# A change to a kernel

A Trainium2 kernel in raw Bass. Each change is traced through the code before it is run; then its result is given, and at the end why.

## The inputs

From the reference program:

~~~python
kernel_name = 'mk_xattn_seq_d4_seqx_r4_67b0c2'
~~~

The reference program's inputs, by name, type and shape:

~~~text
x: float32 [32, 128, 1024]
ctx_4096: float32 [32, 128, 1024]
mask_Bx1x4096_ff1: float32 [32, 1, 1024]
L0_xattn_W_in: float32 [384, 128]
L0_xattn_b_in: float32 [384]
L0_xattn_W_out: float32 [128, 128]
L0_xattn_b_out: float32 [128]
L1_xattn_W_in: float32 [384, 128]
L1_xattn_b_in: float32 [384]
L1_xattn_W_out: float32 [128, 128]
L1_xattn_b_out: float32 [128]
L2_xattn_W1: float32 [6, 6]
L2_xattn_g1: float32 [6]
L2_xattn_b1: float32 [6]
L2_xattn_W2: float32 [3, 6]
L2_xattn_g2: float32 [3]
L2_xattn_b2: float32 [3]
L2_xattn_W3: float32 [1, 3]
L2_xattn_g3: float32 [1]
L2_xattn_b3: float32 [1]
L3_xattn_W_in: float32 [384, 128]
L3_xattn_b_in: float32 [384]
L3_xattn_W_out: float32 [128, 128]
L3_xattn_b_out: float32 [128]
~~~

## The kernel

This version passes the check below. Parts that the changes do not touch are left out, as marked.

~~~python
from contextlib import ExitStack
import numpy as np
import concourse.bass as bass
from concourse import mybir
F32 = mybir.dt.float32
BF16 = mybir.dt.bfloat16
U16 = mybir.dt.uint16
ALU = mybir.AluOpType
ACT = mybir.ActivationFunctionType
AX = mybir.AxisListType
N, C, T = 32, 128, 1024
H, DH, CHUNK = 8, 16, 64
NT = T // 128
K, KP = 30, 32
ROUNDS = KP // 8
EPS = 1e-5
TINY = 1e-20
NEG_BIG = -3.0e38
SIGN_SCALE, SIGN_TIE = 2.0 ** 80, 1e-30
LAYERS = 3
BPB = 2
BODY = N // BPB
BPD = 2
BODY_D = N // BPD
PAIRS = T // (2 * CHUNK)
BSTEPS = LAYERS * PAIRS
STEPS = BPB * BSTEPS
PASSES = BPB * LAYERS
TILES = BPB * NT
SPAN = STEPS // TILES
HALF = T // 2
LAG_SUM, LAG_T, LAG_PV, LAG_O, LAG_Y = 1, 3, 4, 5, 6
LAG_BN, LAG_LN, LAG_TOP = 7, 8, 2
PARTS = [("q", 0), ("q", 1), ("k", 0), ("k", 1), ("v", 0), ("v", 1)]
SQUARE_AT, SPLIT_AT, MASK_AT = 5, 17, 20
XX_AT = {8: (0,), 16: (1, 2)}
SPLITS = 5
LINKS = 7
TABLE_LINKS, SELECT_LINKS, TURN_LINKS = 4, 3, 4
LOW_AT, TABLE_AT, HIGH_AT, OWN_AT = 2, 4, 5, 12
LOW_OUT_AT, LOW_IN_AT = 3, 4
HOT_AT, FETCH_AT, SELECT_AT = 6, 8, 10
APART_AT, R2_AT, YX_AT, ABS_AT, RATIO_AT, ANGLE_AT, TURN_AT, SPH_AT = 33, 35, 38, 40, 41, 44, 46, 47
TAIL = SPH_AT + 1
GROUPS = 32
NF = NT * GROUPS
HALF_G = GROUPS // 2 * 24
TOP_PARTS = ("M0 I0 R0 M1", "I1 R1 M2 I2", "R2 M3 I3")
def real(i, r, per):
    return not isinstance(i, int) or 0 <= i * per + r < BODY * per
# ... lines 51 to 57 left out
        part = s % PAIRS - 2
# ... lines 59 to 64 left out
FIRST_USES = [("xx", 0, h) for h in range(3)] + [(what, 0, h) for what, h in PARTS]
def number_uses():
    number = {}
    for name, rel, h in FIRST_USES:
        number[(name, rel, h)] = len(number)
    for i in range(BODY + 1):
        for s in range(STEPS if i < BODY else TAIL):
            for name, rel, h in uses_of_step(i, s):
                per = BPB if name == "xx" else PASSES
                number[(name, i * per + rel, h)] = len(number)
    return number
NUMBER = number_uses()
NUSE = BPB * 3 + PASSES * (len(PARTS) + 2)
assert NUSE % 2 == 0 and len(NUMBER) == BODY * NUSE
def use_parity(i, use):
    name, rel, h = use
    at = (1 if not isinstance(i, int) else i) * (BPB if name == "xx" else PASSES) + rel
    return NUMBER[(name, at, h)] % 2
def use_count(i, use, each):
    name, rel, h = use
    per = BPB if name == "xx" else PASSES
    if isinstance(i, int):
        return NUMBER[(name, i * per + rel, h)] // each + 1
    n = NUMBER[(name, per + rel, h)]
    for j in range(1, BODY - 1):
        assert NUMBER[(name, j * per + rel, h)] == n + (j - 1) * NUSE
    return i * (NUSE // each) + (n // each - NUSE // each + 1)
def at_least(i, count, before):
    return max(count, before) if isinstance(i, int) else count
def flat(ap):
    return ap.rearrange("p a b -> p (a b)")
START = 1
def start_counts(pool, counts):
    for count in counts:
        pool.sem_inc(count, START)
def attention_and_neighbours(nc, dram, keep):
    with ExitStack() as es:
        def sb(name, shape, dt=F32):
            return es.enter_context(nc.sbuf_tensor(name, shape, dt))
        def ps(name, shape, dt=F32):
            return es.enter_context(nc.psum_tensor(name, shape, dt))
        counts = []
        def sem(name):
            counts.append(es.enter_context(nc.semaphore(name)))
            return counts[-1]
# ... lines 110 to 177 left out
        PJ = ps("PJ", [128, 2, 512])
        PD = ps("PD", [128, 512])
        G = ps("G", [128, 512])
        SC = ps("SC", [128, 2, 512])
        PT = ps("PT", [128, 512])
        OP = ps("OP", [128, 2, 128])
# ... lines 184 to 251 left out
        passed = sem("passed")
        CONSTS = [(ident, dram["ident"]), (head_mask, dram["head_mask"]), (pick3, dram["pick3"]), (ones3, dram["ones3"]),
                  (neg3, dram["neg3"]), (half_neg, dram["half_neg"]), (pow_half, dram["pow_half"]), (perm3, dram["perm3"]), (iota_p, dram["iota_p"]), (iota8, dram["iota8"]), (turns, dram["turns"])]
        NCONST = len(CONSTS) + 4 * LAYERS
        def copied(eng, i, use):
            eng.wait_ge(pj_free[use_parity(i, use)], START + use_count(i, use, 2))
        def landed(eng, arrivals, i, u):
            eng.wait_ge(arrivals[u % BPB], START + (i + u // BPB + 1) * 16)
        def all_steps(eng, step):
            for s in range(STEPS):
                step(0, s)
            with eng.Fori(1, BODY - 1) as i:
                for s in range(STEPS):
                    step(i, s)
            for s in range(STEPS):
                step(BODY - 1, s)
            for s in range(TAIL):
                step(BODY, s)
        def place(r):
            return (r // PAIRS) % LAYERS, r // BSTEPS
        def lagging(i, s, at):
            v, rest_of = divmod(s - BSTEPS - at, BSTEPS)
            return v if rest_of == 0 and real(i, v, BPB) else None
        def lagging_tile(i, s, at):
            v, rest_of = divmod(s - BSTEPS - at, BSTEPS)
            if rest_of % SPAN or not real(i, v, BPB):
                return None
            return v, rest_of // SPAN
        def alone(eng):
            eng.sem_inc(passed, 1)
        block = es.enter_context(nc.Block())
        @block.sync
        def _(sp):
            for u in range(BPB):
                sp.wait_ge(zeroed, START)
                sp.dma_start(ctx[:, u, :], dram["ctx"][u]).then_inc(ctx_in[u], 16)
                if u == 0:
                    for tile, src in CONSTS:
                        sp.dma_start(tile[:, :], src).then_inc(consts_in, 16)
                    for j in range(LAYERS):
                        sp.dma_start(w_in[:, j, :], dram["w_in"][j]).then_inc(consts_in, 16)
# ... lines 293 to 297 left out
            def more(i, v):
                return real(i, v + BPB, BPB)
            def step(i, s):
# ... lines 301 to 341 left out
                if v is not None:
# ... lines 343 to 346 left out
                    for c, row in enumerate((0, 2, 1)):
                        for q in range(4):
                            sp.dma_start(own[32 * q:32 * q + 32, c, :, :], mine[row, q:q + 1].broadcast_to([32, NT, GROUPS])).then_inc(own_in, 16)
                v = lagging(i, s, SPH_AT)
                if v is not None:
# ... lines 352 to 358 left out
            def load_low(i, v, t):
                tile = (i * BPB + v) * NT + t
                sp.wait_ge(fetched, at_least(i, START + 2 * (tile - 1), START))
                alone(sp)
                sp.dma_start(low_all[:, t % 2, :], dram["low"][i * BPB + v][t:t + 1].broadcast_to([128, GROUPS * 128])).then_inc(low_in[t % 2], 16)
            all_steps(sp, step)
            sp.wait_ge(sph_out, START + N * 48)
# ... lines 366 to 373 left out
            def claim(i, use):
                pe.wait_ge(pj_free[use_parity(i, use)], START + use_count(i, use, 2) - 1)
                return PJ[:, use_parity(i, use), :]
            def squares(i, ub, h):
                bank = claim(i, ("xx", ub, h))
                landed(pe, ctx_in, i, ub)
                pe.wait_ge(squared, START + i * BPB + ub + 1)
                if h < 2:
                    pe.matmul(bank, half_neg[:, :], sq[:, h * HALF:(h + 1) * HALF], start=True, stop=True).then_inc(pj_ready, 1)
                    return
                for t in range(NT):
                    pe.matmul(bank[:, 8 + 3 * t:11 + 3 * t], ctx[:, ub % BPB, t * 128:(t + 1) * 128], perm3[:, :], start=True, stop=True)
                for t in range(NT):
                    last = pe.matmul(bank[:, t:t + 1], sq[:, t * 128:(t + 1) * 128], half_neg[:, 0:1], start=True, stop=True)
                last.then_inc(pj_ready, 1)
# ... lines 389 to 404 left out
            def fetch(i, v, t, e):
                tile = (i * BPB + v) * NT + t
                pe.wait_ge(hot_ready, START + tile + 1)
                if t == 0 and e == 0:
                    pe.wait_ge(table_ready, START + i * BPB + v + 1)
                pe.wait_ge(picked_ready, START + 2 * tile + e)
                for g in range(GROUPS // 2):
                    col = (e * (GROUPS // 2) + g) * 128
                    for part in range(3):
                        last = pe.matmul(G[:, g * 24:(g + 1) * 24], hot[:, t % 2, col:col + 128], table[:, v % BPB, part, :],
                                         start=(part == 0), stop=(part == 2))
                last.then_inc(fetched, 1)
            def projected(i, r):
                h = (r % PAIRS) // 4
                bank = claim(i, ("y", r // PAIRS, h))
                pe.wait_ge(o_ready, START + i * STEPS + r + 1)
                pe.matmul(bank, w_out[:, (r // PAIRS) % LAYERS, :], o_t[:, (r // 4) % 2, :], start=True, stop=True).then_inc(pj_ready, 1)
# ... lines 422 to 487 left out
        def _(act):
            act.wait_ge(consts_in, START + 16 * NCONST)
            act.wait_ge(zeroed, START + 2)
            def produced(i, use):
                act.wait_ge(pj_ready, START + use_count(i, use, 1))
                return PJ[:, use_parity(i, use), :], pj_free[use_parity(i, use)]
            def square(i, ub, first):
                landed(act, ctx_in, i, ub)
                if not first:
                    act.wait_ge(pj_ready, START + use_count(i, ("xx", ub - 1, 2), 1))
                    act.wait_ge(dist_row_ready, START + i * BPB + ub)
                act.activation(sq[:, :], ctx[:, ub % BPB, :], ACT.Square).then_inc(squared, 1)
            def squares(i, ub, h):
                bank, free = produced(i, ("xx", ub, h))
                if h < 2:
                    act.wait_ge(dist_row_ready, START + i * BPB + ub)
                    act.activation(vrow[:, h * HALF:(h + 1) * HALF], bank, ACT.Identity).then_inc(free, 1)
                    return
                act.activation(xcol[:, ub % BPB, :], bank[:, 0:32], ACT.Identity, scale=2.0).then_inc(free, 1)
                copied(act, i, ("xx", ub, 2))
                act.wait_ge(table_ready, at_least(i, START + i * BPB + ub - 1, START))
                act.activation(pts[:, ub % BPB, :], xcol[:, ub % BPB, 8:32], ACT.Identity, scale=0.5).then_inc(col_ready, 1)
            def projection(i, name, pw, h):
                done = at_least(i, START + i * STEPS + PAIRS * (pw - 1), START)
                if name != "v":
# ... lines 513 to 515 left out
                    dst, n = (q_t, 0) if name == "q" else (k_t, 1)
                    act.activation(dst[:, pw % 2, h * HALF:(h + 1) * HALF], bank, ACT.Identity, bias=b_in[:, pw % LAYERS, n:n + 1]).then_inc(free, 1)
                    return
                act.wait_ge(pv_ready, done)
# ... lines 520 to 525 left out
            def step(i, s):
# ... lines 527 to 549 left out
                if real(i, r, STEPS):
                    act.wait_ge(transposed, START + i * STEPS + r + 1)
                    act.wait_ge(pv_ready, at_least(i, START + i * STEPS + r - 1, START))
                    act.activation(prob_t[:, r % 2, :], PT[:, :], ACT.Identity).then_inc(pt_ready, 1)
                r = s - LAG_PV
                if real(i, r, STEPS):
# ... lines 556 to 561 left out
                if real(i, r, STEPS) and r % PAIRS == PAIRS - 1 and place(r)[0] < 2:
                    jj, uu = place(r)
                    act.wait_ge(rstd_ready, START + i * 2 * BPB + 2 * uu + jj + 1)
                    act.activation(xb[:, uu % BPB, :], y_b[:, jj, :], ACT.Identity, scale=rstd[:, jj, 1:2], bias=rstd[:, jj, 2:3]).then_inc(applied[jj], 1)
                for e in range(2):
                    at = lagging_tile(i, s, FETCH_AT + e)
                    if at is not None:
                        tile = (i * BPB + at[0]) * NT + at[1]
                        act.wait_ge(fetched, START + 2 * tile + e + 1)
                        act.wait_ge(selected, at_least(i, START + tile - 1, START))
                        act.activation(picked[:, at[1] % 2, e * HALF_G:(e + 1) * HALF_G], G[:, 0:HALF_G], ACT.Identity).then_inc(picked_ready, 1)
                v = lagging(i, s, APART_AT + 1)
                if v is not None:
# ... lines 575 to 613 left out
        def _(pool):
# ... lines 615 to 645 left out
            def masked_keys(i, q):
                qw, qp = q // PAIRS, q % PAIRS
                if qp == 0:
                    copied(pool, i, ("k", qw, 0))
                    copied(pool, i, ("k", qw, 1))
                pool.wait_ge(scored, at_least(i, START + i * STEPS + q - 1, START))
                for ch in range(2):
                    t0 = (2 * qp + ch) * CHUNK
                    kk = k_t[:, qw % 2, t0:t0 + CHUNK].unsqueeze(1).to_broadcast([128, 8, CHUNK])
                    hm = head_mask[:, :].unsqueeze(2).to_broadcast([128, 8, CHUNK])
                    last = pool.tensor_tensor(k_bd[:, q % 2, ch, :].rearrange("p (h k) -> p h k", h=8), kk, hm, ALU.mult)
                last.then_inc(kbd_ready, 1)
# ... lines 658 to 700 left out
            def make_table(i, v):
                b = i * BPB + v
                n = 0
                def then(ins):
                    nonlocal n
                    n += 1
                    ins.then_inc(table_step, 1)
                    pool.wait_ge(table_step, START + b * TABLE_LINKS + n)
                    alone(pool)
# ... lines 710 to 716 left out
                then(pool.tensor_tensor(left[:, 1, :], left[:, 0, :], dst[:, 1, :], ALU.subtract))
                pool.tensor_copy(dst[:, 2, :], left[:, 1, :]).then_inc(table_ready, 1)
            def select(i, v, t):
                tile = (i * BPB + v) * NT + t
                n = 0
                def then(ins):
                    nonlocal n
                    n += 1
                    ins.then_inc(select_step, 1)
                    pool.wait_ge(select_step, START + tile * SELECT_LINKS + n)
# ... lines 727 to 800 left out
            def mask_rows(i, ub):
                landed(dve, mask_in, i, ub)
                dve.wait_ge(scored, at_least(i, START + i * STEPS + BSTEPS * (ub - 1), START))
                dve.tensor_scalar(mask_row[:, ub % BPB, :], mask[0:3, ub % BPB, :], 0.0, neg3[:, 0:1], ALU.is_le, ALU.mult).then_inc(mask_row_ready, 1)
# ... lines 805 to 915 left out
            def indices(i, v):
                b = i * BPB + v
                n = 0
                def link(ins):
                    nonlocal n
                    n += 1
                    ins.then_inc(low_step, 1)
                    dve.wait_ge(low_step, START + b * 2 + n)
                    alone(dve)
                here = nbr[:, v % BPB, :, :].rearrange("p t k -> p (t k)")
                dve.tensor_scalar(low_u[:, :], here, 127, None, ALU.bitwise_and)
                link(dve.transpose(nbr_t[:, :], here))
                dve.wait_ge(low_out, START + b * 64)
                dve.tensor_copy(low[:, :, :].rearrange("p t k -> p (t k)"), low_u[:, :]).then_inc(low_ready, 1)
                link(dve.tensor_scalar(high_u[:, :], nbr_t[:, :], 7, None, ALU.logical_shift_right))
                dve.tensor_copy(high[:, :, :], high_u[:, :].unsqueeze(2).to_broadcast([128, NF, 2])).then_inc(high_pair, 1)
            mask_rows(0, 0)
            all_steps(dve, step)
M_ALL = float(N * T * K)
COLS = N * NF
LOADS = 4
PIECES = 8
PIECE = COLS // PIECES
SLOPE = 0.2
SERIAL = ["sum1", "all1", "centred", "squares1", "sum_sq1", "all_sq1", "var1", "pow1", "u1",
# ... lines 941 to 943 left out
def batch_norms(nc, dram, keep):
    S = keep["sph"][:, :, :]
    att = S[:, 1, :].rearrange("p (m k) -> p m k", k=KP)
    with ExitStack() as es:
        def sb(name, shape, dt=F32):
            return es.enter_context(nc.sbuf_tensor(name, shape, dt))
        def ps(name, shape, dt=F32):
            return es.enter_context(nc.psum_tensor(name, shape, dt))
        def sem(name):
            return es.enter_context(nc.semaphore(name))
# ... lines 954 to 960 left out
        part = sb("part", [128, 6, PIECES])
# ... lines 962 to 981 left out
        SUM = ps("SUM", [128, 16])
# ... lines 983 to 994 left out
        def wait(eng, name):
            eng.wait_ge(serial, SERIAL.index(name) + 1)
        def mark(ins):
            ins.then_inc(serial, 1)
        def piece(x):
            return slice(x * PIECE, (x + 1) * PIECE)
        small = [(w1[:, :, :].rearrange("p a b -> p (a b)"), "W1"), (w2[:, :, :].rearrange("p a b -> p (a b)"), "W2"), (w3[:, :], "W3")]
        small += [(gains[n][:, :], f"g{n + 1}") for n in range(3)] + [(shifts[n][:, :], f"b{n + 1}") for n in range(3)]
        NPAR = len(small) + 1
        @block.sync
        def _(sp):
            for c in range(3):
                sp.dma_start(S[:, c, :].rearrange("p (n k) -> p n k", n=N), dram["sph"][c].rearrange("n p k -> p n k")).then_inc(sph_in[c], 16)
            for dst, name in small:
                sp.dma_start(dst, dram[name].broadcast_to([128, dst.shape[1]])).then_inc(par_in, 16)
            sp.dma_start(counted[:, :], dram["counted"]).then_inc(par_in, 16)
            sp.wait_ge(par_in, 16 * NPAR)
        @block.tensor
        def _(pe):
            pe.wait_ge(par_in, 16 * NPAR)
            for before, name, cols in (("sum1", "all1", 3), ("sum_sq1", "all_sq1", 6), ("sum2", "all2", 3), ("sum_sq2", "all_sq2", 3),
                                       ("sum3", "all3", 1), ("sum_sq3", "all_sq3", 1)):
                wait(pe, before)
                mark(pe.matmul(SUM[:, 0:cols], counted[:, :], partial[:, 0:cols], start=True, stop=True))
        @block.gpsimd
        def _(pool):
            pool.memset(minus_half[:, :], -0.5).then_inc(plink, 1)
            pool.wait_ge(plink, 1)
            n = 1
            for name in ("1", "2", "3"):
                wait(pool, "var" + name)
                pool.tensor_scalar(var_eps[:, :], var[:, :], 1.0, EPS, ALU.mult, ALU.add).then_inc(plink, 1)
                n += 1
                pool.wait_ge(plink, n)
                mark(pool.tensor_tensor(inv[:, :], var_eps[:, :], minus_half[:, :], ALU.pow))
        @block.scalar
        def _(act):
            n = 0
            def squares(width, centre=False):
                nonlocal n
                for c in range(width):
                    for x in range(PIECES):
                        mean_c = {"bias": neg_mean[:, c:c + 1]} if centre else {}
                        last = act.activation(junk_a[:, :], S[:, c, piece(x)], ACT.Square, accum_out=part[:, c, x:x + 1], **mean_c)
                        if (c, x) == (width - 1, PIECES - 1):
                            mark(last)
                        else:
                            n += 1
                            last.then_inc(alink, 1)
                            act.wait_ge(alink, n)
# ... lines 1045 to 1048 left out
            for y in range(6 * PIECES):
                x, j = y // 6, y % 6
                act.wait_ge(lrelued, max(y - 1, 0))
                act.activation(u[:, y % 2, :], S[:, 0, piece(x)], ACT.Identity, scale=u1[:, j, 0:1], bias=shifts[0][:, j:j + 1]).then_inc(lin, 1)
            wait(act, "mean2")
            squares(3, centre=True)
            wait(act, "shift2")
            for y in range(3 * PIECES):
                x, o = y // 3, y % 3
                act.wait_ge(lrelued, 6 * PIECES + max(y - 1, 0))
                act.activation(u[:, y % 2, :], S[:, o, piece(x)], ACT.Identity, scale=gain[:, o:o + 1], bias=shift[:, o:o + 1]).then_inc(act_g, 1)
            wait(act, "mean3")
            squares(1, centre=True)
# ... lines 1062 to 1068 left out
            def link(ins):
                nonlocal n
                n += 1
                ins.then_inc(dlink, 1)
                dve.wait_ge(dlink, n)
# ... lines 1074 to 1175 left out
DM_BANKS = 4
QG = NT // 2 * GROUPS
def neighbour_sum(nc, dram, keep):
    with ExitStack() as es:
        def sb(name, shape, dt=F32):
            return es.enter_context(nc.sbuf_tensor(name, shape, dt))
        def ps(name, shape, dt=F32):
            return es.enter_context(nc.psum_tensor(name, shape, dt))
        counts = []
        def sem(name):
            counts.append(es.enter_context(nc.semaphore(name)))
            return counts[-1]
# ... lines 1188 to 1193 left out
        hi_u = sb("hi_u", [128, NT * KP], U16)
        lo2 = sb("lo2", [128, BPD, NT, GROUPS, 2], BF16)
        hi2 = sb("hi2", [128, 2, QG, 2], BF16)
        iota_m = sb("iota_m", [128, 8], BF16)
        at_n = sb("at_n", [128, NT * KP])
        at_t = sb("at_t", [128, NT * KP])
        rest = sb("d_rest", [128, 2, NT * KP])
        at3 = sb("at3", [128, 3, 2, QG, 2], BF16)
        oh_a = sb("d_oh_a", [128, 2, GROUPS, 128], BF16)
        oh_m = sb("oh_m", [128, 2, QG, 8], BF16)
        compact = sb("compact", [128, 2, 3, QG, 8], BF16)
        placed = sb("placed", [128, 2, 4, 3, QG, 8], BF16)
        spare = [keep["sph"][:, c, 8 * HALF:8 * HALF + 4 * T].rearrange("p (w u n) -> p w u n", w=2, u=BPD) for c in (0, 2)]
        x2, y3 = spare[0][:, 0], spare[0][:, 1]
        x2_t, y = spare[1][:, 0].rearrange("p u (t c) -> p u t c", t=NT), spare[1][:, 1]
        dense = [keep["sph"][:, c, 0:8 * HALF].rearrange("p (m n) -> p m n", m=8) for c in (0, 2)]
        stats = sb("d_stats", [128, 2, 6])
        moments = sb("d_moments", [128, 2])
        rstd = sb("d_rstd", [128, 3])
        DM = ps("DM", [128, DM_BANKS, 512])
        XT = ps("XT", [128, 2, 512])
        AG = ps("AG", [128, 2, 512])
        consts_in = sem("d_consts_in")
        x2_in = [sem(f"x2_in{u}") for u in range(BPD)]
        y3_in = [sem(f"y3_in{u}") for u in range(BPD)]
        copied_in = sem("copied_in")
        split = sem("d_split")
        at_ready = sem("d_at_ready")
        at3_ready = sem("at3_ready")
        oh_ready = sem("d_oh_ready")
        cleared = [sem(f"cleared{h}") for h in range(2)]
        oh_m_ready = sem("oh_m_ready")
        compact_ready = sem("compact_ready")
        placed_in = [sem(f"placed_in{h}") for h in range(2)]
        dense_ready = sem("dense_ready")
        dense_copied = sem("dense_copied")
        xt_ready = sem("xt_ready")
        xt_copied = sem("xt_copied")
        summed = sem("summed")
        read_out = sem("read_out")
# ... lines 1234 to 1237 left out
        normed = sem("d_normed")
        out_done = [sem(f"out_done{u}") for u in range(BPD)]
        dstep = sem("d_dstep")
        dve_stats = sem("dve_stats")
        passed = sem("d_passed")
        CONSTS = [(ident[:, :], "ident"), (iota[:, :], "iota_a"), (iota_m[:, :], "iota_m"), (minus_half[:, :], "pow_half")]
        block = es.enter_context(nc.Block())
        def all_batches(eng, body):
            for u in range(BPD):
                body(0, u)
            with eng.Fori(1, BODY_D - 1) as i:
                for u in range(BPD):
                    body(i, u)
            for u in range(BPD):
                body(BODY_D - 1, u)
        def counter(i, u):
            return lambda n, k=0: (i * BPD + u) * n + k
        def is_first(i, u):
            return isinstance(i, int) and i == 0 and u == 0
        def is_last(i, u):
            return isinstance(i, int) and i == BODY_D - 1 and u == BPD - 1
        @block.sync
        def _(sp):
            for dst, name in CONSTS:
                sp.dma_start(dst, dram[name]).then_inc(consts_in, 16)
            for u in range(BPD):
                sp.wait_ge(out_done[u], START)
                sp.dma_start(x2[:, u, :], dram["x2"][u]).then_inc(x2_in[u], 16)
                sp.dma_start(y3[:, u, :], dram["y3"][u]).then_inc(y3_in[u], 16)
            def spread_blocks(i, u, h):
                b = counter(i, u)
                sp.wait_ge(compact_ready, START + b(2, h + 1))
                sp.sem_inc(passed, 1)
                if is_first(i, u):
                    sp.wait_ge(cleared[h], START + 1)
                else:
                    sp.wait_ge(dense_ready, START + b(2 * NT, NT * (h - 1)))
                sp.sem_inc(passed, 1)
                for q in range(4):
                    sp.dma_start(placed[32 * q:32 * q + 32, h, q, :, :, :], compact[32 * q:32 * q + 32, h, :, :, :]).then_inc(placed_in[h], 16)
            def body(i, u):
                b = counter(i, u)
                spread_blocks(i, u, 1)
                if not is_first(i, u):
                    before, slot = counter(i, u - 1), (u - 1) % BPD
                    if not is_last(i, u):
                        sp.wait_ge(xt_ready, START + before(1, 1))
                        sp.sem_inc(passed, 1)
                        sp.wait_ge(xy_ready, START + before(1, 1))
                        sp.sem_inc(passed, 1)
                        sp.dma_start(x2[:, slot, :], dram["x2"][b(1, 1)]).then_inc(x2_in[slot], 16)
                        sp.wait_ge(read_out, START + before(2, 2))
                        sp.sem_inc(passed, 1)
                        sp.dma_start(y3[:, slot, :], dram["y3"][b(1, 1)]).then_inc(y3_in[slot], 16)
                    sp.wait_ge(normed, START + before(1, 1))
                    sp.sem_inc(passed, 1)
                    sp.dma_start(dram["out"][before(1)], y[:, slot, :]).then_inc(out_done[slot], 16)
                if not is_last(i, u):
                    spread_blocks(i, u + 1, 0)
            spread_blocks(0, 0, 0)
            all_batches(sp, body)
            sp.wait_ge(normed, START + N)
            sp.dma_start(dram["out"][N - 1], y[:, BPD - 1, :]).then_inc(out_done[BPD - 1], 16)
            for u in range(BPD):
                sp.wait_ge(out_done[u], START + BODY_D * 16)
        @block.tensor
        def _(pe):
            pe.wait_ge(consts_in, START + 16 * len(CONSTS))
            def weighted_sum(b, u, hh, part):
                if part == 0:
                    pe.wait_ge(xt_copied, START + b(1, 1))
                    pe.wait_ge(dense_copied, START + b(2 * NT, 8 * hh + 8))
                    pe.wait_ge(read_out, START + b(2))
                for m in range(4 * part, 4 * part + 4):
                    last = pe.matmul(AG[:, hh, :], x2_t[:, u, m, :], dense[hh][:, m, :], start=(m == 0), stop=(m == 7))
                if part == 1:
                    last.then_inc(summed, 1)
            def body(i, u):
                b = counter(i, u)
                pe.wait_ge(x2_in[u], START + (i + 1) * 16)
                pe.wait_ge(xt_copied, START + b(1))
                for t in range(NT):
                    last = pe.transpose(XT[:, t // 4, (t % 4) * 128:(t % 4 + 1) * 128], x2[:, u, t * 128:(t + 1) * 128], ident[:, :])
                last.then_inc(xt_ready, 1)
                for t in range(NT):
                    pe.wait_ge(oh_ready, START + b(NT, t + 1))
                    if t % 4 == 0:
                        pe.wait_ge(placed_in[t // 4], START + b(64, 64))
                    for e in range(2):
                        x = 2 * t + e
                        if x >= DM_BANKS or not is_first(i, u):
                            pe.wait_ge(dense_copied, START + b(2 * NT, x - DM_BANKS + 1))
                        for g in range(16 * e, 16 * e + 16):
                            col = (t % 4) * GROUPS + g
                            for part in range(3):
                                last = pe.matmul(DM[:, x % DM_BANKS, (g % 16) * 32:(g % 16 + 1) * 32].rearrange("p (q m) -> p q m", q=4),
                                                 oh_a[:, t % 2, g, :], placed[:, t // 4, :, part, col, :], start=(part == 0), stop=(part == 2))
                        last.then_inc(dense_ready, 1)
                    if t < 2 and not is_first(i, u):
                        before = counter(i, u - 1)
                        weighted_sum(before, (u - 1) % BPD, 1, t)
                    if t in (4, 5):
                        weighted_sum(b, u, 0, t - 4)
            all_batches(pe, body)
            last_batch = counter(BODY_D - 1, BPD - 1)
            for part in range(2):
                weighted_sum(last_batch, BPD - 1, 1, part)
        @block.scalar
        def _(act):
            def weights(b):
                act.wait_ge(at_ready, START + b(1))
                act.activation(at_n[:, :].rearrange("p (n k) -> p n k", k=KP), keep["att"][:, bass.ds(b(NT), NT), :],
                               ACT.Identity).then_inc(copied_in, 1)
            def normalise(b, u):
                act.wait_ge(rstd_ready, START + b(1, 1))
                act.activation(y[:, u, :], y[:, u, :], ACT.Identity, scale=rstd[:, 1:2], bias=rstd[:, 2:3]).then_inc(normed, 1)
            def body(i, u):
                b = counter(i, u)
                act.wait_ge(xt_ready, START + b(1, 1))
                if not is_first(i, u):
                    act.wait_ge(summed, START + b(2, -1))
                act.activation(x2_t[:, u, :, :].rearrange("p t c -> p (t c)"), flat(XT[:, :, :]), ACT.Identity).then_inc(xt_copied, 1)
                for x in range(2 * NT):
                    t, e = x // 2, x % 2
                    act.wait_ge(dense_ready, START + b(2 * NT, x + 1))
                    if x == NT and not is_first(i, u):
                        act.wait_ge(summed, START + b(2))
                    src = DM[:, x % DM_BANKS, :].rearrange("p (g q m) -> p m q g", q=4, m=8)
                    dst = dense[t // 4][:, :, (t % 4) * 128:(t % 4 + 1) * 128].rearrange("p m (q e g) -> p e m q g", q=4, e=2)[:, e]
                    act.activation(dst, src, ACT.Identity).then_inc(dense_copied, 1)
                    if x == 3 and not is_last(i, u):
                        weights(counter(i, u + 1))
                    if x == 7 and not is_first(i, u):
                        normalise(counter(i, u - 1), (u - 1) % BPD)
            weights(counter(0, 0))
            all_batches(act, body)
            normalise(counter(BODY_D - 1, BPD - 1), BPD - 1)
        @block.gpsimd
        def _(pool):
            start_counts(pool, counts)
            def split_weights(b, u, read_before):
                n = 0
                def then(ins):
                    nonlocal n
                    n += 1
                    ins.then_inc(split, 1)
                    pool.wait_ge(split, START + b(4, n))
                    pool.sem_inc(passed, 1)
                parts = at3[:, :, :, :, :].rearrange("p s h c two -> p s (h c) two")
                wide = [128, NT * KP, 2]
                pool.wait_ge(at_ready, START + b(1, 1))
                if read_before:
                    pool.wait_ge(compact_ready, START + b(2))
                pool.sem_inc(passed, 1)
                then(pool.tensor_copy(parts[:, 0], at_t[:, :].unsqueeze(2).to_broadcast(wide)))
                then(pool.tensor_tensor(rest[:, 0, :], at_t[:, :], parts[:, 0, :, 0], ALU.subtract))
                then(pool.tensor_copy(parts[:, 1], rest[:, 0, :].unsqueeze(2).to_broadcast(wide)))
                then(pool.tensor_tensor(rest[:, 1, :], rest[:, 0, :], parts[:, 1, :, 0], ALU.subtract))
                pool.tensor_copy(parts[:, 2], rest[:, 1, :].unsqueeze(2).to_broadcast(wide)).then_inc(at3_ready, 1)
                pool.wait_ge(at3_ready, START + b(1, 1))
            def inverse_deviation(b):
                pool.wait_ge(moments_ready, START + b(1, 1))
                pool.wait_ge(normed, START + b(1))
                pool.sem_inc(passed, 1)
                pool.tensor_scalar(rstd[:, 0:1], moments[:, 1:2], 1.0, EPS, ALU.mult, ALU.add).then_inc(pool_ln, 1)
                pool.wait_ge(pool_ln, START + b(2, 1))
                pool.sem_inc(passed, 1)
                pool.tensor_tensor(rstd[:, 1:2], rstd[:, 0:1], minus_half[:, :], ALU.pow).then_inc(pool_ln, 1)
                pool.wait_ge(pool_ln, START + b(2, 2))
                pool.sem_inc(passed, 1)
                pool.tensor_scalar(rstd[:, 2:3], moments[:, 0:1], rstd[:, 1:2], -1.0, ALU.mult, ALU.mult).then_inc(rstd_ready, 1)
            def body(i, u):
                b = counter(i, u)
                pool.wait_ge(x2_in[u], START + (i + 1) * 16)
                pool.wait_ge(y3_in[u], START + (i + 1) * 16)
                pool.sem_inc(passed, 1)
                pool.tensor_tensor(y3[:, u, :], y3[:, u, :], x2[:, u, :], ALU.add).then_inc(xy_ready, 1)
                if not is_first(i, u):
                    inverse_deviation(counter(i, u - 1))
                if not is_last(i, u):
                    split_weights(counter(i, u + 1), (u + 1) % BPD, not is_first(i, u))
            pool.wait_ge(consts_in, START + 16 * len(CONSTS))
            pool.memset(placed[:, 1, :, :, :, :], 0.0).then_inc(cleared[1], 1)
            split_weights(counter(0, 0), 0, False)
            all_batches(pool, body)
            inverse_deviation(counter(BODY_D - 1, BPD - 1))
        @block.vector
        def _(dve):
            dve.wait_ge(consts_in, START + 16 * len(CONSTS))
            def indices(b, u):
                n = 0
                def link(ins):
                    nonlocal n
                    n += 1
                    ins.then_inc(dstep, 1)
                    dve.wait_ge(dstep, START + b(D_STEPS, n))
                link(dve.tensor_copy(nb[:, :], keep["nbr"][:, bass.ds(b(1), 1), :].rearrange("p u k -> p (u k)")))
                link(dve.transpose(nb_t[:, :], nb[:, :]))
                dve.tensor_scalar(lo_u[:, :], nb_t[:, :], 127, None, ALU.bitwise_and)
                link(dve.tensor_scalar(hi_u[:, :], nb_t[:, :], 7, None, ALU.logical_shift_right))
                wide = [128, NT * KP, 2]
                dve.tensor_copy(lo2[:, u, :, :, :].rearrange("p t g two -> p (t g) two"), lo_u[:, :].unsqueeze(2).to_broadcast(wide))
                link(dve.tensor_copy(hi2[:, :, :, :].rearrange("p h c two -> p (h c) two"), hi_u[:, :].unsqueeze(2).to_broadcast(wide)))
                assert n == D_STEPS
            def weights(b):
                dve.wait_ge(copied_in, START + b(1, 1))
                dve.wait_ge(at3_ready, START + b(1))
                dve.transpose(at_t[:, :], at_n[:, :]).then_inc(at_ready, 1)
            def spread(b, i, u, t):
                if t >= 2 or not is_first(i, u):
                    dve.wait_ge(dense_ready, START + b(2 * NT, 2 * (t - 1)))
                wide = [128, GROUPS, 64, 2]
                dve.tensor_tensor(oh_a[:, t % 2, :, :].rearrange("p g (a two) -> p g a two", two=2),
                                  lo2[:, u, t, :, :].unsqueeze(2).to_broadcast(wide),
                                  iota[:, :].rearrange("p (a two) -> p a two", two=2).unsqueeze(1).to_broadcast(wide), ALU.is_equal).then_inc(oh_ready, 1)
            def one_hot_blocks(b):
                wide = [128, 2 * QG, 4, 2]
                dve.tensor_tensor(oh_m[:, :, :, :].rearrange("p h c (m two) -> p (h c) m two", two=2),
                                  hi2[:, :, :, :].rearrange("p h c two -> p (h c) two").unsqueeze(2).to_broadcast(wide),
                                  iota_m[:, :].rearrange("p (m two) -> p m two", two=2).unsqueeze(1).to_broadcast(wide), ALU.is_equal).then_inc(oh_m_ready, 1)
            def compact_blocks(b, i, u, h):
                if h == 0:
                    dve.wait_ge(oh_m_ready, START + b(1, 1))
                    dve.wait_ge(at3_ready, START + b(1, 1))
                dve.wait_ge(placed_in[h], START + b(64))
                wide = [128, QG, 4, 2]
                for part in range(3):
                    last = dve.tensor_tensor(compact[:, h, part, :, :].rearrange("p c (m two) -> p c m two", two=2),
                                             oh_m[:, h, :, :].rearrange("p c (m two) -> p c m two", two=2),
                                             at3[:, part, h, :, :].unsqueeze(2).to_broadcast(wide), ALU.mult)
                last.then_inc(compact_ready, 1)
            def read_sum(b, u, hh):
                dve.wait_ge(summed, START + b(2, hh + 1))
                half = slice(hh * HALF, (hh + 1) * HALF)
                dve.tensor_tensor(y[:, u, half], AG[:, hh, :], y3[:, u, half], ALU.add).then_inc(read_out, 1)
            def moments_of(b, u):
                read_sum(b, u, 1)
                dve.wait_ge(read_out, START + b(2, 2))
                dve.bn_stats(stats[:, 0, :], y[:, u, 0:HALF])
                dve.bn_stats(stats[:, 1, :], y[:, u, HALF:T]).then_inc(dve_stats, 1)
                dve.wait_ge(dve_stats, START + b(1, 1))
                dve.wait_ge(rstd_ready, START + b(1))
                dve.sem_inc(passed, 1)
                dve.bn_aggr(moments[:, :], stats[:, :, :]).then_inc(moments_ready, 1)
            def body(i, u):
                b = counter(i, u)
                for t in range(NT):
                    spread(b, i, u, t)
                    if t == 2 and not is_first(i, u):
                        moments_of(counter(i, u - 1), (u - 1) % BPD)
                    if t == 3 and not is_last(i, u):
                        indices(counter(i, u + 1), (u + 1) % BPD)
                    if t == 4 and not is_last(i, u):
                        weights(counter(i, u + 1))
                    if t == 5 and not is_last(i, u):
                        one_hot_blocks(counter(i, u + 1))
                    if t >= 6 and not is_last(i, u):
                        compact_blocks(counter(i, u + 1), i, (u + 1) % BPD, t - 6)
                    if t == 6:
                        dve.wait_ge(xy_ready, START + b(1, 1))
                        dve.wait_ge(out_done[u], START + i * 16)
                        read_sum(b, u, 0)
            dve.memset(placed[:, 0, :, :, :, :], 0.0).then_inc(cleared[0], 1)
            indices(counter(0, 0), 0)
            weights(counter(0, 0))
            one_hot_blocks(counter(0, 0))
            for h in range(2):
                compact_blocks(counter(0, 0), 0, 0, h)
            all_batches(dve, body)
            moments_of(counter(BODY_D - 1, BPD - 1), BPD - 1)
D_STEPS = 4
def build(nc, dram):
    with ExitStack() as es:
        keep = {"nbr": es.enter_context(nc.sbuf_tensor("nbr_all", [128, N, NT * KP], U16))}
        attention_and_neighbours(nc, dram, keep)
        keep["sph"] = es.enter_context(nc.sbuf_tensor("sph_all", [128, 3, COLS], F32))
        batch_norms(nc, dram, keep)
        neighbour_sum(nc, dram, keep)
def high_bits(a):
    return (np.asarray(a, np.float32).view(np.uint32) >> 16).astype(np.uint16)
def widened(bits):
    return (np.asarray(bits).astype(np.uint32) << 16).view(np.float32)
def constants():
# ... lines 1521 to 1537 left out
    out["turns"] = np.tile(np.array([SIGN_TIE, np.pi / 2], np.float32), (128, 1))
    out["iota8"] = high_bits(np.tile(np.arange(8, dtype=np.float32)[None, :], (128, 1)))
# ... lines 1540 to 1543 left out
    out["iota_a"] = high_bits(np.tile(np.arange(128, dtype=np.float32)[None, :], (128, 1)))
    out["iota_m"] = high_bits(np.tile(np.arange(8, dtype=np.float32)[None, :], (128, 1)))
    return out
_LAYER_NAMES = ["L0_xattn", "L1_xattn", "L3_xattn"]
def kernel(**inputs):
# ... lines 1549 to 1552 left out
    def given(name, a):
        a = np.ascontiguousarray(a)
        arrays[f"in_{name}"] = a
        return nc.dram_tensor(f"in_{name}", a.shape, mybir.dt.from_np(a.dtype), kind="ExternalInput").ap()
# ... lines 1557 to 1569 left out
    dram["low"] = nc.dram_tensor("low_scratch", (N, NT, GROUPS * 128), BF16, kind="Internal").ap()
    dram["sph"] = [nc.dram_tensor(f"sph_scratch{c}", (N, 128, NF), F32, kind="Internal").ap() for c in range(3)]
    dram["x2"] = nc.dram_tensor("x2_scratch", (N, C, T), F32, kind="Internal").ap()
    dram["y3"] = nc.dram_tensor("y3_scratch", (N, C, T), F32, kind="Internal").ap()
    dram["out"] = nc.dram_tensor("out", (N, C, T), F32, kind="ExternalOutput").ap()
# ... lines 1575 to 1578 left out
~~~

## The check

Each version is built for the chip and then run in the instruction-level simulator with its race detector on. The run must end, and the outputs must be finite and agree with the reference within bounds. A version can fail by a data race, a semaphore race, a deadlock, NaN or inf, wrong values, a read of memory that it has not written, or a refusal by the build. The simulator fills memory that was never written with NaN and refuses most reads of bytes that still belong to an earlier tile. The race detector takes semaphore waits and drains, with what follows from them, as order. Queue order serves between TensorE's matmuls and transposes, except in the row-tile case below; on another engine it does not order a compute instruction's write after an earlier compute instruction's read, whatever the distance. It also counts as data races, when nothing orders them, two engines on one PSUM bank and 32-partition quadrant, reads included; two matmuls from different row tiles of one tiling mode into one bank and quadrant; and two Pool instructions in which different Q7 cores both read or both write the same 16 partitions, the cores being counted from each operand's start partition. A wait on an engine's compute instruction covers its earlier compute instructions. Most reads of SBUF or PSUM bytes last written under another tensor's name are refused, padding included.

## Change 1, to the kernel above

~~~diff
--- before.py
+++ after.py
@@ -1202,7 +1202,7 @@
         oh_a = sb("d_oh_a", [128, 2, GROUPS, 128], BF16)
         oh_m = sb("oh_m", [128, 2, QG, 8], BF16)
         compact = sb("compact", [128, 2, 3, QG, 8], BF16)
-        placed = sb("placed", [128, 2, 4, 3, QG, 8], BF16)
+        placed = sb("placed", [128, 2, 3, GROUPS, 32], BF16)
         spare = [keep["sph"][:, c, 8 * HALF:8 * HALF + 4 * T].rearrange("p (w u n) -> p w u n", w=2, u=BPD) for c in (0, 2)]
         x2, y3 = spare[0][:, 0], spare[0][:, 1]
         x2_t, y = spare[1][:, 0].rearrange("p u (t c) -> p u t c", t=NT), spare[1][:, 1]
@@ -1221,10 +1221,11 @@
         at_ready = sem("d_at_ready")
         at3_ready = sem("at3_ready")
         oh_ready = sem("d_oh_ready")
-        cleared = [sem(f"cleared{h}") for h in range(2)]
+        cleared = sem("cleared")
         oh_m_ready = sem("oh_m_ready")
         compact_ready = sem("compact_ready")
-        placed_in = [sem(f"placed_in{h}") for h in range(2)]
+        dve_placed = sem("dve_placed")
+        act_placed = sem("act_placed")
         dense_ready = sem("dense_ready")
         dense_copied = sem("dense_copied")
         xt_ready = sem("xt_ready")
@@ -1252,6 +1253,10 @@
                 body(BODY_D - 1, u)
         def counter(i, u):
             return lambda n, k=0: (i * BPD + u) * n + k
+        def own_columns(t, q):
+            quad = slice(32 * q, 32 * q + 32)
+            return (placed[quad, t % 2, :, :, 8 * q:8 * q + 8],
+                    compact[quad, t // 4, :, (t % 4) * GROUPS:(t % 4 + 1) * GROUPS, :])
         def is_first(i, u):
             return isinstance(i, int) and i == 0 and u == 0
         def is_last(i, u):
@@ -1264,20 +1269,8 @@
                 sp.wait_ge(out_done[u], START)
                 sp.dma_start(x2[:, u, :], dram["x2"][u]).then_inc(x2_in[u], 16)
                 sp.dma_start(y3[:, u, :], dram["y3"][u]).then_inc(y3_in[u], 16)
-            def spread_blocks(i, u, h):
-                b = counter(i, u)
-                sp.wait_ge(compact_ready, START + b(2, h + 1))
-                sp.sem_inc(passed, 1)
-                if is_first(i, u):
-                    sp.wait_ge(cleared[h], START + 1)
-                else:
-                    sp.wait_ge(dense_ready, START + b(2 * NT, NT * (h - 1)))
-                sp.sem_inc(passed, 1)
-                for q in range(4):
-                    sp.dma_start(placed[32 * q:32 * q + 32, h, q, :, :, :], compact[32 * q:32 * q + 32, h, :, :, :]).then_inc(placed_in[h], 16)
             def body(i, u):
                 b = counter(i, u)
-                spread_blocks(i, u, 1)
                 if not is_first(i, u):
                     before, slot = counter(i, u - 1), (u - 1) % BPD
                     if not is_last(i, u):
@@ -1292,9 +1285,6 @@
                     sp.wait_ge(normed, START + before(1, 1))
                     sp.sem_inc(passed, 1)
                     sp.dma_start(dram["out"][before(1)], y[:, slot, :]).then_inc(out_done[slot], 16)
-                if not is_last(i, u):
-                    spread_blocks(i, u + 1, 0)
-            spread_blocks(0, 0, 0)
             all_batches(sp, body)
             sp.wait_ge(normed, START + N)
             sp.dma_start(dram["out"][N - 1], y[:, BPD - 1, :]).then_inc(out_done[BPD - 1], 16)
@@ -1321,17 +1311,16 @@
                 last.then_inc(xt_ready, 1)
                 for t in range(NT):
                     pe.wait_ge(oh_ready, START + b(NT, t + 1))
-                    if t % 4 == 0:
-                        pe.wait_ge(placed_in[t // 4], START + b(64, 64))
+                    pe.wait_ge(dve_placed, START + b(NT, t + 1))
+                    pe.wait_ge(act_placed, START + b(NT, t + 1))
                     for e in range(2):
                         x = 2 * t + e
                         if x >= DM_BANKS or not is_first(i, u):
                             pe.wait_ge(dense_copied, START + b(2 * NT, x - DM_BANKS + 1))
                         for g in range(16 * e, 16 * e + 16):
-                            col = (t % 4) * GROUPS + g
                             for part in range(3):
-                                last = pe.matmul(DM[:, x % DM_BANKS, (g % 16) * 32:(g % 16 + 1) * 32].rearrange("p (q m) -> p q m", q=4),
-                                                 oh_a[:, t % 2, g, :], placed[:, t // 4, :, part, col, :], start=(part == 0), stop=(part == 2))
+                                last = pe.matmul(DM[:, x % DM_BANKS, (g % 16) * 32:(g % 16 + 1) * 32], oh_a[:, t % 2, g, :],
+                                                 placed[:, t % 2, part, g, :], start=(part == 0), stop=(part == 2))
                         last.then_inc(dense_ready, 1)
                     if t < 2 and not is_first(i, u):
                         before = counter(i, u - 1)
@@ -1351,6 +1340,12 @@
             def normalise(b, u):
                 act.wait_ge(rstd_ready, START + b(1, 1))
                 act.activation(y[:, u, :], y[:, u, :], ACT.Identity, scale=rstd[:, 1:2], bias=rstd[:, 2:3]).then_inc(normed, 1)
+            def place(b, t):
+                act.wait_ge(compact_ready, START + b(2, t // 4 + 1))
+                for q in (2, 3):
+                    dst, src = own_columns(t, q)
+                    last = act.activation(dst, src, ACT.Identity)
+                last.then_inc(act_placed, 1)
             def body(i, u):
                 b = counter(i, u)
                 act.wait_ge(xt_ready, START + b(1, 1))
@@ -1365,11 +1360,18 @@
                     src = DM[:, x % DM_BANKS, :].rearrange("p (g q m) -> p m q g", q=4, m=8)
                     dst = dense[t // 4][:, :, (t % 4) * 128:(t % 4 + 1) * 128].rearrange("p m (q e g) -> p e m q g", q=4, e=2)[:, e]
                     act.activation(dst, src, ACT.Identity).then_inc(dense_copied, 1)
+                    if x % 2 == 1 and x < 12:
+                        place(b, (x + 3) // 2)
+                    elif x % 2 == 1 and not is_last(i, u):
+                        place(counter(i, u + 1), (x - 13) // 2)
                     if x == 3 and not is_last(i, u):
                         weights(counter(i, u + 1))
                     if x == 7 and not is_first(i, u):
                         normalise(counter(i, u - 1), (u - 1) % BPD)
             weights(counter(0, 0))
+            act.wait_ge(cleared, START + 1)
+            for t in range(2):
+                place(counter(0, 0), t)
             all_batches(act, body)
             normalise(counter(BODY_D - 1, BPD - 1), BPD - 1)
         @block.gpsimd
@@ -1417,7 +1419,6 @@
                 if not is_last(i, u):
                     split_weights(counter(i, u + 1), (u + 1) % BPD, not is_first(i, u))
             pool.wait_ge(consts_in, START + 16 * len(CONSTS))
-            pool.memset(placed[:, 1, :, :, :, :], 0.0).then_inc(cleared[1], 1)
             split_weights(counter(0, 0), 0, False)
             all_batches(pool, body)
             inverse_deviation(counter(BODY_D - 1, BPD - 1))
@@ -1450,6 +1451,12 @@
                 dve.tensor_tensor(oh_a[:, t % 2, :, :].rearrange("p g (a two) -> p g a two", two=2),
                                   lo2[:, u, t, :, :].unsqueeze(2).to_broadcast(wide),
                                   iota[:, :].rearrange("p (a two) -> p a two", two=2).unsqueeze(1).to_broadcast(wide), ALU.is_equal).then_inc(oh_ready, 1)
+                if t % 4 == 0:
+                    dve.wait_ge(compact_ready, START + b(2, t // 4 + 1))
+                for q in (0, 1):
+                    dst, src = own_columns(t, q)
+                    last = dve.tensor_copy(dst, src)
+                last.then_inc(dve_placed, 1)
             def one_hot_blocks(b):
                 wide = [128, 2 * QG, 4, 2]
                 dve.tensor_tensor(oh_m[:, :, :, :].rearrange("p h c (m two) -> p (h c) m two", two=2),
@@ -1459,7 +1466,9 @@
                 if h == 0:
                     dve.wait_ge(oh_m_ready, START + b(1, 1))
                     dve.wait_ge(at3_ready, START + b(1, 1))
-                dve.wait_ge(placed_in[h], START + b(64))
+                if not is_first(i, u):
+                    dve.wait_ge(act_placed, START + b(NT, 4 * h + 4 - NT))
+                    dve.wait_ge(dve_placed, START + b(NT, 4 * h + 4 - NT))
                 wide = [128, QG, 4, 2]
                 for part in range(3):
                     last = dve.tensor_tensor(compact[:, h, part, :, :].rearrange("p c (m two) -> p c m two", two=2),
@@ -1492,12 +1501,12 @@
                     if t == 5 and not is_last(i, u):
                         one_hot_blocks(counter(i, u + 1))
                     if t >= 6 and not is_last(i, u):
-                        compact_blocks(counter(i, u + 1), i, (u + 1) % BPD, t - 6)
+                        compact_blocks(counter(i, u + 1), i, u + 1, t - 6)
                     if t == 6:
                         dve.wait_ge(xy_ready, START + b(1, 1))
                         dve.wait_ge(out_done[u], START + i * 16)
                         read_sum(b, u, 0)
-            dve.memset(placed[:, 0, :, :, :, :], 0.0).then_inc(cleared[0], 1)
+            dve.memset(placed[:, :, :, :, :], 0.0).then_inc(cleared, 1)
             indices(counter(0, 0), 0)
             weights(counter(0, 0))
             one_hot_blocks(counter(0, 0))
~~~

### Trace

**Step 1. The hunks in order.**
- `placed` goes from `[128, 2, 4, 3, QG, 8]` to `[128, 2, 3, GROUPS, 32]` BF16, so the slot becomes `t % 2`.
- `cleared` becomes one semaphore; `placed_in` goes; `dve_placed` and `act_placed` come.
- `own_columns(t, q)` gives a 32-partition destination and source.
- SP: `spread_blocks` goes, with its waits on `compact_ready`, `cleared`, `dense_ready`.
- PE: waits on both new counts per `t`; the moving operand is `placed[:, t % 2, part, g, :]`.
- ACT: `place` for q = 2, 3; calls at odd x and in the prologue.
- Pool: its half of the memset goes.
- DVE: copies for q = 0, 1 in `spread`; new waits in `compact_blocks`; argument `u + 1` instead of the modulo; one memset of all of `placed`.

**Step 2. Shapes, space and operand rules.** QG is 4·32 = 128. Old `placed` took 2·4·3·128·8·2 = 49152 bytes per partition; the new one takes 2·3·32·32·2 = 12288. Space shrinks, and three semaphores replace four. `own_columns` yields destination `[32, 3, 32, 8]` and source `[32, 3, 32, 8]`, which agree. Start partitions are 0, 32, 64, 96, source and destination alike, with three free dims; ACT already takes three in the `dst` of its dense copy. Each new copy has one SBUF tensor input, so the Trainium skill's VectorE page, which ties its hang to an instruction with two SBUF inputs in different quadrants, gives no trigger. Legal.

**Step 3. Are the columns the same ones?** Old output was `"p (q m) -> p q m"`, so column 8q+m came from `placed[.., q, part, col, m]`, with col = (t%4)·32+g. Now column 8q+m of `placed[:, t % 2, part, g, :]` on quadrant q holds `compact[quad, t // 4, part, (t % 4)*32+g, m]`. For t=5, g=7, q=2: compact half 1, col 39, placed columns 16..23. The old read was half 1, col 39, block 2. Equal. On quadrant q the other 24 columns must be zero: the memset covers both slots and only own columns are ever rewritten. BF16 copies of BF16 data change no value. The 32-column output keeps its place in DM, so ACT's `"p (g q m) -> p m q g"` still matches.

**Step 4. Who writes `placed` before its first read, and is the clear ordered?** ACT: `act.wait_ge(cleared, START + 1)` needs Pool's start and DVE's increment together, so 2 cannot be met by one alone. DVE itself never waits on `cleared`. Is memset before its copies then unordered? After the memset, `indices(counter(0, 0), 0)` runs `link`, whose `dve.wait_ge(dstep, START + b(D_STEPS, n))` waits on later DVE instructions, and such a wait covers earlier ones. That closes it. PE gets the clear through `dve_placed`.

**Step 5. Does ACT overwrite a slot still being read?** `place` sits after `act.wait_ge(dense_ready, START + b(2 * NT, x + 1))`.
- x=1: dense_ready ≥ 16b+2, so tile 0 is finished; `place(b, 2)`, slot 0.
- x=3, 5, 7, 9, 11: tiles 3, 4, 5, 6, 7, after tiles 1 to 5.
- x=13: count 14 means tile 6 done; next batch's tile 0, slot 0.
- x=15: tile 7 done; next tile 1, slot 1.

The prologue does tiles 0 and 1 of batch 0. So `act_placed` rises in tile order, eight per batch, and `pe.wait_ge(act_placed, START + b(NT, t + 1))` names the right tile. In the last batch `not is_last` stops x=13 and 15. The increment is on the q=3 copy; ACT is strict FIFO and a wait on it covers the q=2 copy.

**Step 6. The same question for DVE.** `spread` first waits `dense_ready ≥ START + b(16, 2*(t-1))`. For t=2 that is tile 0 done; for t=0 of a later batch it is b·16−2, the previous tile 6; for t=1 it is the whole previous batch. These are the last readers of each slot. In the first batch t=0 and 1 have no earlier reader. The order of the copies against their older writes two tiles before follows from PE having waited on `dve_placed`.

**Step 7. Compact: is it read after write?** ACT waits `compact_ready ≥ b(2, t//4+1)` each time. DVE waits at t=0 and t=4, even on its own product; tiles 1–3 and 5–7 lie behind those waits. Beyond Pool's start, only DVE increments the count, half 0 then half 1.

**Step 8. Compact rewritten too early?** `compact_blocks` for batch b+1 waits `act_placed` and `dve_placed` at 8(b+1)+4h−4. For h=0 that is tiles 0–3 of batch b, the only readers of half 0; for h=1 all eight. Does the guard misjudge the first batch? The prologue call passes (0, 0), with no prior readers. With the old `(u + 1) % BPD`, i=0, u=1 would have passed u=0 and skipped the wait; the diff passes 2, so `is_first` is false. No gap.

**Step 9. A cycle of waits?** First, the prologue: ACT `weights`, DVE transposes, Pool splits, DVE makes compact, ACT places 0 and 1. Nothing there needs PE. Middle batch, around its end: ACT at x=13 waits for compact h=0 of the next batch. DVE makes that at t=6, needing `act_placed` tile 3 (x=3), `at3_ready` (ACT's weights at x=3, DVE t=4, Pool), and dense_ready 10 for `spread(6)`. None needs x=13. DVE at t=7 needs dense_ready 12 and `act_placed` 8, met at x=11, which needs dense_ready 12 from PE tile 5. PE tile 7 needs ACT's tile 7 and DVE's `spread(7)`, neither behind x=13.

`read_sum(b, u, 0)` at t=6 needs the sum PE issues at t=4, 5, behind dense_copied 8. `place(b, 5)` at x=7 precedes `normalise`, and its compact half was made in the previous batch. At the next batch's start PE tile 1 needs ACT's x=15 place, which needs only h=0. The chain moves.

**Step 10. What leaves with the SP blocks?** SP's remaining transfers keep their own waits: `xt_ready`, `xy_ready`, `read_out`, `normed`. PE lost `placed_in`, but its `oh_a` read has `oh_ready`. `oh_m` is rewritten at t=5 after DVE's `compact_ready` and `dstep` waits. `at3` is guarded in Pool by `compact_ready ≥ b(2)`, unchanged. DVE's old `placed_in` wait protected only compact, now covered by Step 8. Pool's removed memset fed only `cleared[1]`, whose sole waiter also went.

**Step 11. PSUM.** DM banks x % 4 and the `dense_copied` wait are unchanged; `place` reads and writes SBUF only, so no new bank pairing arises. Tensors shifted by the smaller allocation (`stats`, `moments`, `rstd`) are written by `bn_stats`, `bn_aggr` and Pool before being read.

**Step 12. Weighing.** No fault followed from any step. The riskiest new access is ACT writing the next batch's tiles 0 and 1 into slots PE has just read; `act.wait_ge(dense_ready, START + b(2 * NT, x + 1))` at x=13 and 15 closes it. The next riskiest, compact's rewrite, is closed by the two waits in `compact_blocks`. The forecast is that the version will pass.

Verdict before the run: it passes the check (chance of passing: 90 in 100).

### Result

The version passed the check. It also gave the right result on a Trainium2 chip.

## Why change 1 passed

A near version failed with a data race:

~~~text
RaceCondition: Single-core race (core 0)
WRITE(compact) without proper synchronization with prior op READ(compact) which is DVE instruction #5919, but this WRITE is only synchronized with DVE instructions through #5917.
Prior Instruction I-27947 : DVE TensorCopy out=[dt.bfloat16@placed_set:[[6144, 32], [32, 96], [1, 8]]] in=[dt.bfloat16@compact_set+3584:[[6144, 32], [1024, 3], [1, 256]]] 
Current Instruction I-27964 : DVE TensorTensor wait:S[act_placed]>=9 out=[dt.bfloat16@compact_set+3072:[[6144, 128], [1, 1024]]] in=[dt.bfloat16@oh_m_set+1024:[[2048, 128], [1, 1024]], dt.bfloat16@at3_set+256:[[1536, 128], [2, 128], [0, 4], [1, 2]]] op=AluOpType.mult 
~~~

From that version to this one:

~~~diff
--- before.py
+++ after.py
@@ -1467,5 +1467,7 @@
                     dve.wait_ge(oh_m_ready, START + b(1, 1))
                     dve.wait_ge(at3_ready, START + b(1, 1))
-                dve.wait_ge(act_placed, START + b(NT, 4 * h + 4 - NT) if not is_first(i, u) else START)
+                if not is_first(i, u):
+                    dve.wait_ge(act_placed, START + b(NT, 4 * h + 4 - NT))
+                    dve.wait_ge(dve_placed, START + b(NT, 4 * h + 4 - NT))
                 wide = [128, QG, 4, 2]
                 for part in range(3):
~~~

The easiest place to break was the rewrite of `compact` for the next batch. The old readers were DMAs, and `dve.wait_ge(placed_in[h], START + b(64))` covered them all. Now `own_columns` is read by ACT and by DVE itself, so the rewriting engine is also a reader. The check's stated rule decides: outside TensorE, queue order does not order a compute instruction's write after an earlier compute instruction's read.

The near version waited on `act_placed` alone. Its message names the pair. The write goes to `compact_set+3072`, which is half 1, behind `act_placed>=9`. The prior read is at `+3584`, which is 512 elements or 64 columns into that half, hence tile 6, copied by DVE.

ACT's eighth count follows `dense_ready` for tile 5, and `spread` at t=7 also waits only for tile 5. DVE's copies for tiles 4 and 5 are thus covered, those for 6 and 7 are not. Half 0 is rewritten at t=6, after `dense_ready` has shown tile 4 done, so tiles 0 to 3 were covered even there.

The added `dve.wait_ge(dve_placed, START + b(NT, 4 * h + 4 - NT))` asks for 9 at that point, which is tile 7's copies complete. The whole change passed in the simulator and gave the right result on the chip; the near version on a chip is not run.

The trace in hindsight. Step 8 decided it: it named both waits in `compact_blocks`, worked out 8(b+1)+4h−4, and found tiles 0–3 for half 0 and all eight for half 1. The recount agrees. It did not single out that DVE's own reads need the second wait; the near run shows this for tile 6. Step 12 ranked the slot rewrite in `placed` first and `compact` second, while the near failure was in `compact`. The pass settles for the simulator the cycle examined in Step 9.

To carry over. When copies move from DMA queues onto the engine that later rewrites their source, check that the rewrite waits on that engine's own copies as well as on the other engine's, up to the last tile read.
